# A change to a kernel

A Trainium2 kernel in raw Bass. Each change is traced through the code before it is run; then its result is given, and at the end why.

## The inputs

From the reference program:

~~~python
kernel_name = 'mk_recurrent_d2_jaxref_r8_4bae57'
~~~

The reference program's inputs, by name, type and shape:

~~~text
L0_attn_x: float32 [16, 512, 128]
L0_attn_Wq: float32 [128, 1024]
L0_attn_Wkv: float32 [128, 64]
L0_attn_null_kv: float32 [64]
L0_attn_Wout: float32 [1024, 128]
L0_ffn_w_gate: int32 [384, 128]
L0_ffn_w_up: int32 [384, 128]
L0_ffn_w_down: int32 [128, 384]
L1_attn_W_qkv: float32 [128, 384]
L1_attn_b_qkv: float32 [384]
L1_attn_W_proj: float32 [128, 128]
L1_attn_b_proj: float32 [128]
L1_ffn_Win: float32 [128, 64]
L1_ffn_bin_: float32 [64]
L1_ffn_W1: float32 [64, 16]
L1_ffn_b1: float32 [64, 16]
L1_ffn_W2: float32 [64, 16]
L1_ffn_b2: float32 [64]
L1_ffn_Wout: float32 [64, 128]
L1_ffn_bout: float32 [128]
~~~

## The kernel

This version passes the check below. Parts that the changes do not touch are left out, as marked.

~~~python
from contextlib import ExitStack
import numpy as np
import concourse.bass as bass
from concourse import mybir
F32 = mybir.dt.float32
F32R = mybir.dt.float32r
BF16 = mybir.dt.bfloat16
I32 = mybir.dt.int32
ALU = mybir.AluOpType
ACT = mybir.ActivationFunctionType
P = 128
B, T, D = 16, 512, 128
NB = T // P
H = 16
NG = 4
GH = H // NG
D0 = 64
D1 = D // H
HID = 384
NHID = HID // P
M1, IN1 = 64, 16
NE = M1 * IN1 // P
EPS = 1e-5
CHAIN = (10, 15)
RING = 8
NEG = -1e30
DEQ = 1.0 / 127.0
RES = {}
_at = 0
for _name, _n in [("ident", P), ("wkv", P), ("vs", P), ("maskq", T), ("maskk", P), ("onehot", NG * 32), ("lowmask", 2),
                  ("bqk", 2 * NG), ("bqk_low", 2 * NG), ("wv", P), ("bv", P), ("wp", P), ("bp", P), ("win", P),
                  ("bin", 1), ("w1", NE), ("b1", NE), ("w2", NE * 32), ("b2", 1), ("wo1", P), ("bout", P)]:
    RES[_name] = (_at, _at + _n)
    _at += _n
NRES = _at
STG = {"wq": (0, 1024), "qk": (1024, 2048), "sel": (2048, 3072), "exp": (3072, 4096)}
NSTG = 4096
ST2 = {"nullsel": (0, 1024), "null": (1024, 1088)}
NST2 = 1088
KOFF = (0, 512, 896, 1152)
SPANS = [(slice(P * kb, P * kb + P), slice(P * kb, T), slice(*o)) for kb, o in enumerate(((0, 512), (0, 384), (0, 256), (256, 512)))]
def kw(kb):
    return T - P * kb
ROOM = {"ln0": 2, "nx0": 1, "xt0": 2, "kv": 1, "vs": 1, "prep0": 2, "sm0": 0.42, "st0": 0.6, "gate": 1, "up": 1,
        "down": 3, "max0": 0.7, "mt0": 0.5, "av0": 1.2, "den": 0.88, "denc": 1, "lt": 3, "rt": 2.8, "norm": 2,
        "out0": 1, "ln1": 1.5, "nx1": 3, "xt1": 3, "prep1": 3, "v1": 2.4, "s1": 2, "ex": 1, "con": 1, "ffo": 2,
        "sm1": 2, "st1": 2, "max1": 0.6, "mt1": 1, "av1": 1, "tr": 1, "att": 2, "proj": 2}
UNTIL = 0.97
def room(stp):
    return ROOM[stp[0]] if stp[0] in ROOM else ROOM[f"{stp[0]}{stp[1]}"]
def width(stp):
    return (1, GH)[stp[1]] if stp[0] in ("st", "sm") else 0
def units(layer, *heads):
    return [(kind, layer, h, u) for u in range(3) for kind, h in heads]
def spread_over(a, b, until):
    at = []
    for which, steps, end in ((0, a, 1), (1, b, until)):
        t, total = 0, sum(room(stp) for stp in steps)
        for stp in steps:
            at.append((t / total * end, which, len(at), stp))
            t += room(stp)
    return [stp for *_, stp in sorted(at)]
def first_half():
    s = [("ln", 0), ("nx", 0), ("xt", 0), ("kv",), ("prep0", 0), ("prep0", 1), ("vs",), ("gate", 0), ("up", 0)]
    s += units(0, ("sm", 0))
    s += units(0, ("sm", 1)) + [("gate", 1), ("up", 1)] + units(0, ("sm", 2)) + [("gate", 2)] + units(0, ("sm", 3))
    s += [("max", 0, 0), ("up", 2), ("prep0", 2), ("mt", 0, 0), ("down",)]
    for g in range(NG):
        h, p, more = GH * g, GH * g // 2, g + 1 < NG
        a = units(0, ("st", h), ("st", h + 1)) + [("av0", p, 0), ("av0", p, 1)] + units(0, ("st", h + 2), ("st", h + 3))
        if more:
            b = [("prep0", p + 3)] + units(0, ("sm", h + 4)) + units(0, ("sm", h + 5))
            a = spread_over(a, b + units(0, ("sm", h + 6)) + units(0, ("sm", h + 7)), 1) + [("max", 0, g + 1)]
        s += a + [("av0", p + 1, 0), ("av0", p + 1, 1)]
        if more:
            s += [("mt", 0, g + 1)]
        if g + 2 < NG:
            s += [("prep0", p + 4)]
        s += [("den", g)]
    return s + [("denc",)]
def second_half():
    s = [("lt",), ("rt",), ("norm", 0)]
    for p in range(1, H // 2):
        s += [("norm", p), ("out0", p - 1)]
    s += [("out0", H // 2 - 1), ("ln", 1), ("nx", 1), ("xt", 1)]
    s += [("prep1", 0), ("v1",), ("s1",), ("ex", 0), ("ex", 1), ("sm", 1, 0, 0)]
    s += [("ex", 2), ("ex", 3), ("sm", 1, 0, 1), ("con", 0), ("ex", 4), ("ex", 5)]
    s += [("sm", 1, 0, 2), ("ex", 6), ("ex", 7)]
    s += [("max", 1, 0), ("con", 1), ("mt", 1, 0), ("prep1", 1), ("ffo",)]
    for g in range(NG):
        n, more = g + 1, g + 1 < NG
        if more:
            s += [("st", 1, g, 0), ("sm", 1, n, 0), ("sm", 1, n, 1), ("st", 1, g, 1), ("sm", 1, n, 2)]
            s += [("max", 1, n), ("st", 1, g, 2), ("mt", 1, n)]
        else:
            s += [("st", 1, g, 0), ("st", 1, g, 1), ("st", 1, g, 2)]
        if g + 2 < NG:
# ... lines 98 to 100 left out
def merged(first, second):
    order = spread_over(first, second, UNTIL)
    kept = []
    while order:
        stp = order.pop(0)
        kept.append(stp)
        if stp[0] in ("av0", "av1") and stp[2] == 0:
# ... lines 108 to 115 left out
    order = kept
    for one, other in ((("lt",), ("gate", 0)), (("out0", H // 2 - 1), ("down",)), (("out0", H // 2 - 1), ("den", 0)),
                       (("down",), ("ex", 0)), (("vs",), ("xt", 1)), (("xt", 0), ("nx", 1)), (("nx", 0), ("ln", 1)),
                       (("lt",), ("max", 0, 0)), (("proj",), ("denc",))):
        assert order.index(one) < order.index(other), (one, other)
    return order
SUMS = 7
def bank_plan(steps):
    uses, order = [0] * 8, {}
    turn = 0
    def take(name, bank=None):
        nonlocal turn
        if bank is None:
            bank, turn = turn % 7, turn + 1
        order[name] = (bank, uses[bank])
        uses[bank] += 1
    for st in steps:
        kind = st[0]
        if kind in ("st", "sm") and st[1] == 1:
            for j in range(GH):
                take(st + (j,))
        elif kind in ("st", "sm"):
            take(st)
        elif kind == "prep1":
            take(("prep1", "q", st[1]))
            take(("prep1", "k", st[1]))
        elif kind in ("den", "out0"):
            if st[1] == 0:
                take((kind,), SUMS)
        elif kind in ("av0", "av1"):
            if st[2] == 0:
                take(st[:2])
        elif kind not in ("ln", "nx", "max", "denc"):
            take(st)
    return order, uses
class Trip:
    def __init__(self, steps, full, banks, bank_filled, bank_drained):
        self.steps = steps
        self.unit, self.uses = bank_plan(steps)
        self.full, self.banks, self.bank_filled, self.bank_drained = full, banks, bank_filled, bank_drained
        self.missing = [0] * 8
    def _before(self, i, b):
        return 0 if isinstance(i, int) and i == 0 else i * self.full[b] - self.missing[b]
    def _plan(self, name):
        return self.unit[name[0] if isinstance(name[0], tuple) else name]
    def has(self, *name):
        return name in self.unit
    def bank(self, *name):
        return self.banks[self._plan(name)[0]]
    def filled(self, *name):
        return self.bank_filled[self._plan(name)[0]]
    def drained(self, *name):
        return self.bank_drained[self._plan(name)[0]]
    def nth(self, i, *name):
        b, k = self._plan(name)
        return self._before(i, b) + (k + 1)
    def after(self, i, *name):
        b, k = self._plan(name)
        return self._before(i, b) + (k + 2)
    def distinct(self, own, *names):
        last = {}
        for name in names:
            b, k = self.unit[name]
            if b != (self.unit[own][0] if own else None) and k >= self.unit[last.get(b, name)][1]:
                last[b] = name
        return last.values()
    def earlier(self, i, b):
        return self._before(i, b) + 1
def two_layers(nc, x_d, res_d, stg_d, st2_d, wout_d, wg_d, wu_d, wd_d, out_d):
    with ExitStack() as ctx:
        def sb(name, shape, dt=F32):
            return ctx.enter_context(nc.sbuf_tensor(name, shape, dt))
        def sem(name):
            return ctx.enter_context(nc.semaphore(name))
# ... lines 190 to 206 left out
        k_lead, k_rest = sb("k_lead", [P, T], F32R), sb("k_rest", [P, 2, T], F32R)
        v0, s_null = sb("v0", [P, NB, D0]), sb("s_null", [P, H, NB])
        q_rest, cut1 = sb("q_rest", [P, 2, T], F32R), sb("cut1", [P, T], F32R)
        q_two, q_max = sb("q_two", [P, RING, T], F32R), sb("q_max", [P, RING, T], F32R)
# ... lines 211 to 228 left out
        banks = [ctx.enter_context(nc.psum_tensor(f"bank{n}", [P, T], F32)) for n in range(8)]
# ... lines 230 to 232 left out
        def R(name):
            return res[:, RES[name][0]:RES[name][1]]
        ident = R("ident")
        counts = {}
        def counting(name, per, half=0, step=1, base=0):
            s = sem(name)
            counts[s.name] = per, half, step, base
            return s
        def count(i, s, n):
            per, half, step, base = counts[s.name]
            return i * (per * step) + (n + base - half * per) * step
# ... lines 244 to 251 left out
        lead_made = counting("lead0_made", 2 + H // 2), counting("lead1_made", 2 + 2 * NG, 1)
        parts_made = counting("parts0_made", NG), counting("parts1_made", NG, 1)
        q_top = [counting(f"q_top{n}", 5 * H // 8, 0, 16) for n in range(4)]
        q_rows = counting("q_rows", H, 0, 16)
# ... lines 256 to 261 left out
        passed = sem("passed")
# ... lines 263 to 268 left out
        for trip in trips:
            trip.missing = [n - k for n, k in zip(full, trips[0].uses)]
        lead_of = {}
# ... lines 272 to 278 left out
        def _(sp):
# ... lines 280 to 290 left out
            def trip_sp(i, trip):
                bank, filled, drained, nth, after, earlier = trip.bank, trip.filled, trip.drained, trip.nth, trip.after, trip.earlier
                for stp in trip.steps:
# ... lines 294 to 298 left out
                    elif kind == "lt":
                        sp.wait_ge(out_stored, count(i, out_stored, 0))
                        sp.sem_inc(passed, 1)
                        sp.dma_start(x1_t[:], xv[i - 1]).then_inc(x_reloaded, 16)
                    elif kind == "prep0":
                        p = stp[1]
                        r, made = 2 * p % RING, q_top[p % 4]
                        rest = q_rest[:, p % 2, :].bitcast(F32)
                        up, low = slice(0, D0), slice(D0, P)
                        sp.wait_ge(lead_made[0], count(i, lead_made[0], lead_of[stp]))
                        sp.sem_inc(passed, 1)
                        sp.dma_start(q_two[up, r, :].bitcast(F32), q_max[up, r, :].bitcast(F32)).then_inc(made, 16)
                        sp.dma_start(q_two[low, r + 1, :].bitcast(F32), q_max[low, r, :].bitcast(F32)).then_inc(made, 16)
                        sp.wait_ge(drained(stp), after(i, stp))
                        sp.sem_inc(passed, 1)
                        sp.dma_start(q_two[low, r, :].bitcast(F32), rest[up]).then_inc(made, 16)
                        sp.dma_start(q_two[up, r + 1, :].bitcast(F32), rest[low]).then_inc(made, 16)
                        sp.dma_start(q_max[low, r + 1, :].bitcast(F32), q_max[low, r, :].bitcast(F32)).then_inc(made, 16)
                    elif kind == "mt":
                        layer, g = stp[1:]
                        src = max_t[layer][:, g % 2, :].bitcast(F32)
                        sp.wait_ge(drained(stp), after(i, stp))
                        sp.sem_inc(passed, 1)
                        if layer == 0:
                            for j in range(GH):
                                r, top = (GH * g + j) % RING, (0 if j % 2 else D0)
                                sp.dma_start(q_max[top:top + 2, r, :].bitcast(F32), src[8 * j:8 * j + 8]).then_inc(q_rows, 16)
                        else:
                            for j in range(GH):
                                sp.dma_start(q1_st[32 * j + 24:32 * j + 26, g % 2, :].bitcast(F32),
                                             src[8 * j:8 * j + 8]).then_inc(q1_rows, 16)
                    elif kind == "proj":
                        sp.wait_ge(out_made, count(i, out_made, 1))
                        sp.sem_inc(passed, 1)
                        sp.dma_start(ov[i - 1], x1_t[:]).then_inc(out_stored, 16)
            trip_sp(0, trips[0])
            with sp.Fori(1, B) as i:
                trip_sp(i, trips[1])
            trip_sp(B, trips[2])
            sp.wait_ge(out_stored, 16 * (B + 1))
            sp.wait_ge(x_loaded, 16 * (B + 1))
        @block.gpsimd
        def _(pool):
            ones = v1[:, :, 0:H * (D1 + 1)].rearrange("p n (h c) -> p n h c", h=H)[:, :, :, D1]
            for b in range(8):
                pool.sem_inc(bank_drained[b], 1)
            pool.sem_inc(out_stored, 16)
            nc.gpsimd.memset(half_neg[:], -0.5).then_inc(setup_g, 1)
            nc.gpsimd.memset(q_max[:].bitcast(F32), 0.0).then_inc(setup_g, 1)
            nc.gpsimd.memset(k_rest[:].bitcast(F32), 0.0).then_inc(setup_g, 1)
            nc.gpsimd.memset(rt_in[:], 0.0).then_inc(setup_g, 1)
            nc.gpsimd.memset(v1[:], 0.0).then_inc(setup_g, 1)
            pool.wait_ge(setup_g, 5)
            nc.gpsimd.memset(k_rest[D0:D0 + 2, 0, :].bitcast(F32), -1.0).then_inc(setup_g, 1)
            pool.wait_ge(setup_g, 6)
            nc.gpsimd.memset(k_rest[0:2, 1, :].bitcast(F32), -1.0).then_inc(setup_g, 1)
# ... lines 355 to 357 left out
            def rstd_of(i, layer):
                pool.wait_ge(var_made[layer], count(i, var_made[layer], 1))
                nc.gpsimd.tensor_tensor(rstd[:], var_e[:], half_neg[:], ALU.pow).then_inc(rstd_made[layer], 1)
# ... lines 361 to 367 left out
        def _(act):
            def copy(out, in_):
                return nc.scalar.activation(out, in_, ACT.Copy)
# ... lines 371 to 373 left out
            def trip_act(i, trip):
                bank, filled, drained, nth, after, earlier = trip.bank, trip.filled, trip.drained, trip.nth, trip.after, trip.earlier
                for stp in trip.steps:
                    kind = stp[0]
                    if kind == "xt":
                        act.wait_ge(filled(stp), nth(i, stp))
                        ps = bank(stp)
                        copy(xf[:], ps[:])
                        copy(x_lead[stp[1]][:], ps[:]).then_inc(lead_made[stp[1]], 1)
                    elif kind == "kv":
                        act.wait_ge(filled(stp), nth(i, stp))
                        ps = bank(stp)
                        copy(k_lead[:], ps[:]).then_inc(lead_made[0], 1)
                    elif kind == "prep0":
                        act.wait_ge(filled(stp), nth(i, stp))
                        ps = bank(stp)
                        copy(q_max[:, 2 * stp[1] % RING, :], ps[:]).then_inc(lead_made[0], 1)
                    elif kind == "prep1":
                        g = stp[1]
                        for n, which in enumerate("qk"):
                            act.wait_ge(filled("prep1", which, g), nth(i, "prep1", which, g))
                            ps = bank("prep1", which, g)
                            if n == 1:
                                act.wait_ge(drained("prep1", "q", g), after(i, "prep1", "q", g))
                            elif g >= 1:
                                act.wait_ge(drained("prep1", "k", g - 1), after(i, "prep1", "k", g - 1))
                            nc.scalar.activation(cut1[:], ps[:], ACT.Identity,
                                                 scale=R("lowmask")[:, n:n + 1],
                                                 bias=R("bqk_low")[:, NG * n + g:NG * n + g + 1]).then_inc(lead_made[1], 1)
                    elif kind == "mt":
                        layer, g = stp[1:]
# ... lines 405 to 407 left out
                        if layer == 0:
# ... lines 409 to 411 left out
                            nc.scalar.activation(p_null[:, GH * g:GH * g + GH, :], p_arg[:, GH * g:GH * g + GH, :],
                                                                  ACT.Exp, scale=D0 ** -0.5).then_inc(p_null_made, 1)
                    elif kind == "st" and stp[1] == 0:
                        h, u = stp[2:]
# ... lines 416 to 420 left out
                        nc.scalar.activation(probs[0][:, h % GH, a:b], ps[:, 0:b - a], ACT.Exp,
                                             scale=float(D0) ** -0.5).then_inc(drained(stp), 1)
                    elif kind == "st":
                        g, u = stp[2:]
                        if u == 0 and g >= 1:
                            act.wait_ge(filled("av1", g - 1), nth(i, "av1", g - 1))
                        a, b = ((0, 512), (512, 896), (896, 1280))[u]
                        for j in range(GH):
# ... lines 429 to 433 left out
                    elif kind == "gate":
                        act.wait_ge(filled(stp), nth(i, stp))
                        ps = bank(stp)
                        if stp[1] >= 1:
                            act.wait_ge(drained("gate", stp[1] - 1), after(i, "gate", stp[1] - 1))
                        nc.scalar.activation(th[:], ps[:], ACT.Tanh, scale=0.5).then_inc(th_made[0], 1)
                    elif kind == "down":
# ... lines 441 to 443 left out
                    elif kind == "av0" and stp[2] == 1:
                        p = stp[1]
                        act.wait_ge(filled("av0", p), nth(i, "av0", p))
                        copy(o0[:, p, :], bank("av0", p)[:]).then_inc(drained("av0", p), 1)
                    elif kind == "denc":
                        if trip.has("proj"):
# ... lines 450 to 458 left out
                    elif kind == "s1":
                        act.wait_ge(filled(stp), nth(i, stp))
                        ps = bank(stp)
                        act.wait_ge(drained("prep1", "k", 0), after(i, "prep1", "k", 0))
                        nc.scalar.activation(s_parts, ps[:], ACT.Identity, bias=R("bin")).then_inc(lead_made[1], 1)
                    elif kind == "ex":
                        n = stp[1]
# ... lines 466 to 477 left out
                    elif kind == "av1" and stp[2] == 1:
                        g = stp[1]
                        act.wait_ge(filled("av1", g), nth(i, "av1", g))
                        copy(o1[:, g, :], bank("av1", g)[:]).then_inc(drained("av1", g), 1)
                    elif kind == "att":
                        act.wait_ge(filled(stp), nth(i, stp))
# ... lines 484 to 490 left out
        def _(dve):
# ... lines 492 to 494 left out
            def setup(ins):
                nonlocal n
                n += 1
                ins.then_inc(setup_b, 1)
                dve.wait_ge(setup_b, n)
            def stg(name):
                return stage[:, STG[name][0]:STG[name][1]]
            def cut_weights(lead, rest, full):
                setup(v.tensor_copy(lead, full))
                setup(v.tensor_tensor(rest, full, lead.bitcast(F32), ALU.subtract))
# ... lines 505 to 513 left out
                setup(v.tensor_reduce(R("vs")[:, D0 + h:D0 + h + 1], gated0[:, 0:D0], mybir.AxisListType.X, ALU.add))
# ... lines 515 to 523 left out
            def trip_dve(i, trip):
                bank, filled, drained, nth, after, earlier = trip.bank, trip.filled, trip.drained, trip.nth, trip.after, trip.earlier
                chained = [iter(range(1, n + 1)) for n in CHAIN]
                for stp in trip.steps:
# ... lines 528 to 551 left out
                    elif kind == "xt":
                        dve.wait_ge(lead_made[stp[1]], count(i, lead_made[stp[1]], lead_of[stp]))
                        ps = bank(stp)
                        v.tensor_tensor(x_rest[stp[1]][:], ps[:], x_lead[stp[1]][:].bitcast(F32),
                                        ALU.subtract).then_inc(drained(stp), 1)
                    elif kind == "kv":
                        dve.wait_ge(lead_made[0], count(i, lead_made[0], lead_of[stp]))
                        ps = bank(stp)
                        v.tensor_tensor(k_rest[0:D0, 0, :], ps[0:D0, :], k_lead[0:D0, :].bitcast(F32), ALU.subtract)
                        v.tensor_tensor(k_rest[D0:P, 1, :], ps[D0:P, :], k_lead[D0:P, :].bitcast(F32),
                                        ALU.subtract).then_inc(drained(stp), 1)
                    elif kind == "vs":
                        dve.wait_ge(filled(stp), nth(i, stp))
                        ps = bank(stp)[:].rearrange("p (n c) -> p n c", n=NB)
                        v.tensor_copy(v0[:], ps[:, :, 0:D0])
                        v.tensor_copy(s_null[:].rearrange("p h n -> p n h"), ps[:, :, D0:D0 + H]).then_inc(drained(stp), 1)
                    elif kind == "prep0":
                        p = stp[1]
                        dve.wait_ge(lead_made[0], count(i, lead_made[0], lead_of[stp]))
                        if p >= 2:
                            dve.wait_ge(q_top[p % 4 - 2], count(i, q_top[p % 4 - 2], 5 * ((p - 2) // 4 + 1)))
                        v.tensor_tensor(q_rest[:, p % 2, :], bank(stp)[:], q_max[:, 2 * p % RING, :].bitcast(F32),
                                        ALU.subtract).then_inc(drained(stp), 1)
                    elif kind == "prep1":
                        g = stp[1]
                        if g >= 2:
                            dve.wait_ge(drained("st", 1, g - 2, 2, GH - 1), after(i, "st", 1, g - 2, 2, GH - 1))
                        for n, (which, dst) in enumerate((("q", q1_st[:, g % 2, :]), ("k", k1_st[:, g % 2, :]))):
                            dve.wait_ge(lead_made[1], count(i, lead_made[1], lead_of[stp] - 1 + n))
                            v.scalar_tensor_tensor(dst, bank("prep1", which, g)[:], R("bqk")[:, NG * n + g:NG * n + g + 1],
                                                   cut1[:].bitcast(F32), ALU.add, ALU.subtract).then_inc(drained("prep1", which, g), 1)
                    elif kind == "sm":
                        layer, n, u = stp[1:]
                        for name, h in [(stp, n)] if layer == 0 else [(stp + (j,), GH * n + j) for j in range(GH)]:
                            dve.wait_ge(filled(name), nth(i, name))
                            ps = bank(name)
                            dve.sem_inc(passed, 1)
                            for qb in ((3,), (2, 0), (1,))[u]:
                                w, at = P * (qb + 1), (P if qb == 2 else 0)
                                last = v.tensor_tensor_reduce(ps[:, at:at + w], ps[:, at:at + w], R("maskq")[:, T - w:T], 1.0, -3e38,
                                                              ALU.add, ALU.max, rowmax[layer][:, h % GH, qb:qb + 1])
                            last.then_inc(drained(name), 1)
                    elif kind == "max":
                        layer, g = stp[1:]
                        name = ("sm", 0, GH * g + 3, 2) if layer == 0 else ("sm", 1, g, 2, GH - 1)
                        dve.wait_ge(drained(*name), after(i, *name))
                        if layer == 0:
                            sn = s_null[:, GH * g:GH * g + GH, :]
                            v.tensor_tensor(rowmax[layer][:], rowmax[layer][:], sn, ALU.max).then_inc(dve_chain[layer], 1)
                            dve.wait_ge(dve_chain[layer], count(i, dve_chain[layer], next(chained[layer])))
                            v.tensor_tensor(p_arg[:, GH * g:GH * g + GH, :], sn, rowmax[layer][:],
                                            ALU.subtract).then_inc(p_arg_made, 1)
                        mp = max_parts[layer][:, g % 2, :].rearrange("p (h c n) -> p h c n", c=2, h=GH)
                        lead, rest = mp[:, :, 0], mp[:, :, 1]
                        v.tensor_copy(lead.bitcast(F32R), rowmax[layer][:]).then_inc(dve_chain[layer], 1)
                        dve.wait_ge(dve_chain[layer], count(i, dve_chain[layer], next(chained[layer])))
                        v.tensor_tensor(rest, rowmax[layer][:], lead, ALU.subtract).then_inc(parts_made[layer], 1)
                    elif kind == "gate":
                        dve.wait_ge(th_made[0], count(i, th_made[0], stp[1] + 1))
                        if stp[1] >= 1:
                            dve.wait_ge(drained("up", stp[1] - 1), after(i, "up", stp[1] - 1))
                        ps = bank(stp)
                        v.scalar_tensor_tensor(hg[:], th[:], 1.0, ps[:], ALU.add, ALU.mult).then_inc(drained(stp), 1)
                    elif kind == "up":
                        dve.wait_ge(filled(stp), nth(i, stp))
                        ps = bank(stp)
                        dve.wait_ge(drained("gate", stp[1]), after(i, "gate", stp[1]))
                        v.tensor_tensor(hidden[:, stp[1], :], ps[:], hg[:], ALU.mult).then_inc(drained(stp), 1)
                    elif kind == "down":
# ... lines 621 to 664 left out
                    elif kind == "s1":
                        dve.wait_ge(lead_made[1], count(i, lead_made[1], lead_of[stp]))
                        ps = bank(stp)
                        v.scalar_tensor_tensor(s_parts[M1:P, :], ps[M1:P, :], R("bin")[M1:P], s_parts[M1:P, :].bitcast(F32),
# ... lines 669 to 710 left out
        def _(pe):
# ... lines 712 to 718 left out
            def trip_pe(i, trip):
                bank, filled, drained, nth, after, earlier = trip.bank, trip.filled, trip.drained, trip.nth, trip.after, trip.earlier
                def three(ps, w_lead, w_rest, x_l, x_r):
                    mm(ps, w_lead, x_l, start=True, stop=False)
                    mm(ps, w_rest, x_l, start=False, stop=False)
                    return mm(ps, w_lead, x_r, start=False, stop=True)
                def masked(ps, u):
                    if u < 2:
                        mm(ps[:, 0:P], maskk_b[:], ident_b[:], start=True, stop=False, skip_group_check=True)
                    else:
                        both_diag = ps[:].rearrange("p (n c) -> p n c", n=2)[:, :, 0:P]
                        mm(both_diag, maskk_b[:], ident_b[:].unsqueeze(1).broadcast_to([P, 2, P]), start=True, stop=False,
                           skip_group_check=True)
                def queries(q, qs):
                    return q[:, qs] if qs.stop - qs.start > P else q[:, qs].unsqueeze(1).broadcast_to([q.shape[0], 2, P])
                for stp in trip.steps:
# ... lines 735 to 742 left out
                    elif kind == "kv":
# ... lines 744 to 746 left out
                        ps = bank(stp)
                        mm(ps[:], R("wkv"), xf[:], start=True, stop=True).then_inc(filled(stp), 1)
                    elif kind == "vs":
                        pe.wait_ge(drained(stp), nth(i, stp))
                        ps = bank(stp)
                        for n in range(NB):
                            last = mm(ps[:, P * n:P * n + P], xf[:, P * n:P * n + P], R("vs"), start=True, stop=True)
                        last.then_inc(filled(stp), 1)
                    elif kind == "prep0":
                        h = stp[1]
                        pe.wait_ge(drained(stp), nth(i, stp))
                        three(bank(stp)[:], wq_lead[:, h], wq_rest[:, h], x_lead[0][:], x_rest[0][:]).then_inc(filled(stp), 1)
                    elif kind == "prep1":
                        g = stp[1]
                        if g == 0:
                            for name in trip.distinct(("prep1", "q", g), ("xt", 1)):
                                pe.wait_ge(drained(name), after(i, name))
                        for n, which in enumerate("qk"):
                            name = ("prep1", which, g)
                            pe.wait_ge(drained(name), nth(i, name))
                            three(bank(name)[:], qk_lead[:, n, g], qk_rest[:, n, g], x_lead[1][:],
                                  x_rest[1][:]).then_inc(filled(name), 1)
                    elif kind == "sm" and stp[1] == 0:
                        h, u = stp[2:]
                        if h == 0 and u == 0:
                            pe.wait_ge(drained("kv"), after(i, "kv"))
                        if h % 2 == 0 and u == 0:
                            p = h // 2
                            pe.wait_ge(q_top[p % 4], count(i, q_top[p % 4], 5 * (p // 4 + 1)))
                        pe.wait_ge(drained(stp), nth(i, stp))
                        ps = bank(stp)
                        for qb in ((3,), (0, 2), (1,))[u]:
                            w, at = P * max(qb + 1, 2), (P if qb == 2 else 0)
                            last = mm(ps[:, at:at + w], q_two[:, h % RING, P * qb:P * qb + P], k_lead[:, 0:w], start=True, stop=True)
                        last.then_inc(filled(stp), 1)
                    elif kind == "sm":
                        g, u = stp[2:]
                        pe.wait_ge(drained("prep1", "k", g), after(i, "prep1", "k", g))
                        for m, qb in enumerate(((3,), (0, 2), (1,))[u]):
                            w, at = P * max(qb + 1, 2), (P if qb == 2 else 0)
                            for j in range(GH):
                                name = stp + (j,)
                                if m == 0:
                                    pe.wait_ge(drained(name), nth(i, name))
                                rows = slice(32 * j, 32 * j + 32)
                                last = mm(bank(name)[:, at:at + w], q1_st[rows, g % 2, P * qb:P * qb + P], k1_st[rows, g % 2, 0:w],
                                          start=True, stop=True)
                                if qb in (3, 2, 1):
                                    last.then_inc(filled(name), 1)
                    elif kind == "mt":
                        layer, g = stp[1:]
                        pe.wait_ge(parts_made[layer], count(i, parts_made[layer], g + 1))
                        pe.wait_ge(drained(stp), nth(i, stp))
                        ps = bank(stp)
                        nc.tensor.transpose(ps[0:2 * GH * NB, 0:P], max_parts[layer][:, g % 2, :], ident).then_inc(filled(stp), 1)
                    elif kind == "st" and stp[1] == 0:
                        h, u = stp[2:]
                        if h % GH == 0 and u == 0:
                            pe.wait_ge(q_rows, count(i, q_rows, GH * (h // GH + 1)))
                        pe.wait_ge(drained(stp), nth(i, stp))
                        ps = bank(stp)
                        masked(ps, u)
                        for kb in ((0,), (1,), (2, 3))[u]:
                            ks, qs, o = SPANS[kb]
                            mm(ps[:, o], k_lead[:, ks], queries(q_two[:, h % RING], qs), start=False, stop=False, skip_group_check=True)
                            last = mm(ps[:, o], k_rest[:, h % 2, ks], queries(q_max[:, h % RING], qs), start=False, stop=True,
                                      skip_group_check=True)
                        last.then_inc(filled(stp), 1)
                    elif kind == "st":
                        g, u = stp[2:]
                        if u == 0:
                            pe.wait_ge(q1_rows, count(i, q1_rows, GH * (g + 1)))
                        for j in range(GH):
# ... lines 820 to 822 left out
                        for kb in ((0,), (1,), (2, 3))[u]:
                            ks, qs, o = SPANS[kb]
                            for j in range(GH):
                                rows = slice(32 * j, 32 * j + 32)
                                last = mm(bank(stp + (j,))[:, o], k1_st[rows, g % 2, ks], queries(q1_st[rows, g % 2], qs),
                                          start=False, stop=True, skip_group_check=True)
                                if kb != 2:
                                    last.then_inc(filled(stp + (j,)), 1)
                    elif kind == "gate" or kind == "up":
                        n = 0 if kind == "gate" else 1
                        pe.wait_ge(drained(stp), nth(i, stp))
                        three(bank(stp)[:], wgu_lead[:, n, stp[1]], wgu_rest[:, n, stp[1]], x_lead[0][:],
                              x_rest[0][:]).then_inc(filled(stp), 1)
                    elif kind == "down":
                        for name in trip.distinct(stp, ("up", NHID - 1)):
                            pe.wait_ge(drained(name), after(i, name))
                        pe.wait_ge(drained(stp), nth(i, stp))
                        ps = bank(stp)
                        for n in range(NB):
                            for c in range(NHID):
                                last = mm(ps[:, P * n:P * n + P], hidden[:, c, P * n:P * n + P], wdown[:, c], start=c == 0,
                                          stop=c == NHID - 1)
                        last.then_inc(filled(stp), 1)
                    elif kind == "av0":
                        p, part = stp[1:]
                        if p == 0 and part == 0:
                            for name in trip.distinct(("av0", p), ("vs",)):
                                pe.wait_ge(drained(name), after(i, name))
                        if part == 0:
                            pe.wait_ge(drained("st", 0, 2 * p + 1, 2), after(i, "st", 0, 2 * p + 1, 2))
                            pe.wait_ge(drained("av0", p), nth(i, "av0", p))
                        ps = bank("av0", p)
                        for kb in ((0, 3), (1, 2))[part]:
                            for c in range(2):
                                pr = probs[0][:, (2 * p + c) % GH, KOFF[kb]:KOFF[kb] + kw(kb)]
                                last = mm(ps[D0 * c:D0 * c + D0, P * kb:T], v0[:, kb, :], pr, start=kb == 0, stop=kb == 2,
                                          skip_group_check=True)
                        if part == 1:
                            last.then_inc(filled("av0", p), 1)
                    elif kind == "den":
                        g = stp[1]
                        if g == 0:
                            pe.wait_ge(drained("den"), nth(i, "den"))
                        ps = bank("den")
                        for kb in range(NB):
                            for j in range(GH):
                                pr = probs[0][:, j, KOFF[kb]:KOFF[kb] + kw(kb)]
                                last = mm(ps[32 * j:32 * j + 32, P * kb:T], R("onehot")[:, 32 * g:32 * g + 32], pr,
                                          start=kb == 0 and g == 0, stop=kb == NB - 1 and g == NG - 1, skip_group_check=True)
                        last.then_inc(probs_used, 1)
                        if g == NG - 1:
# ... lines 874 to 889 left out
                    elif kind == "norm":
# ... lines 891 to 893 left out
                        pe.wait_ge(drained(stp), nth(i, stp))
                        mm(bank(stp)[:], sel[:, stp[1]], rt_r[:], start=True, stop=True).then_inc(filled(stp), 1)
                    elif kind == "out0":
                        p = stp[1]
# ... lines 898 to 914 left out
                    elif kind == "s1":
                        pe.wait_ge(drained(stp), nth(i, stp))
                        mm(bank(stp)[:], R("win"), xf[:], start=True, stop=True).then_inc(filled(stp), 1)
                    elif kind == "ex":
                        if stp[1] == 0:
                            for name in trip.distinct(stp, ("s1",)):
                                pe.wait_ge(drained(name), after(i, name))
                        pe.wait_ge(drained(stp), nth(i, stp))
                        mm(bank(stp)[:], spread[:, stp[1]], s_parts, start=True, stop=True).then_inc(filled(stp), 1)
                    elif kind == "con":
                        half = stp[1]
                        pe.wait_ge(drained(stp), nth(i, stp))
                        for name in trip.distinct(stp, ("ex", 4 * half + 2), ("ex", 4 * half + 3)):
                            pe.wait_ge(drained(name), after(i, name))
                        for n in range(4 * half, 4 * half + 4):
                            j = n % 4
                            last = mm(bank(stp)[32 * j:32 * j + 32, :], R("w2")[:, 32 * n:32 * n + 32], pieces[:, j, :],
                                      start=True, stop=True, skip_group_check=True)
                        last.then_inc(filled(stp), 1)
                    elif kind == "ffo":
                        for name in trip.distinct(stp, ("con", 1)):
                            pe.wait_ge(drained(name), after(i, name))
                        pe.wait_ge(drained(stp), nth(i, stp))
                        ps = bank(stp)
                        for n in range(NB):
                            last = mm(ps[:, P * n:P * n + P], g1[:, P * n:P * n + P], R("wo1"), start=True, stop=True)
                        last.then_inc(filled(stp), 1)
                    elif kind == "av1":
                        g, part = stp[1:]
                        if g == 0 and part == 0:
                            for name in trip.distinct(("av1", g), ("v1",)):
                                pe.wait_ge(drained(name), after(i, name))
                        if part == 0:
                            pe.wait_ge(drained("st", 1, g, 2, GH - 1), after(i, "st", 1, g, 2, GH - 1))
                            pe.wait_ge(drained("av1", g), nth(i, "av1", g))
                        ps = bank("av1", g)
                        for kb in ((0, 3), (1, 2))[part]:
                            for j in range(GH):
                                at = (D1 + 1) * (GH * g + j)
                                pr = probs[1][:, j, KOFF[kb]:KOFF[kb] + kw(kb)]
                                last = mm(ps[32 * j:32 * j + 32, P * kb:T], v1[:, kb, at:at + 32], pr, start=kb == 0,
                                          stop=kb == 2, skip_group_check=True)
                        if part == 1:
                            last.then_inc(filled("av1", g), 1)
                    elif kind == "tr":
                        n = stp[1]
                        if n == 0:
                            for name in trip.distinct(stp, ("av1", NG - 1)):
                                pe.wait_ge(drained(name), after(i, name))
                        pe.wait_ge(drained(stp), nth(i, stp))
# ... lines 965 to 988 left out
def kernel(L0_attn_x, L0_attn_Wq, L0_attn_Wkv, L0_attn_null_kv, L0_attn_Wout, L0_ffn_w_gate, L0_ffn_w_up, L0_ffn_w_down,
# ... lines 990 to 995 left out
    rows = lambda v: np.broadcast_to(a(v).reshape(1, -1), (P, a(v).size))
# ... lines 997 to 1015 left out
    vs = np.zeros((P, P), f)
# ... lines 1017 to 1041 left out
    two = lambda v: np.concatenate([v, v], axis=1)
# ... lines 1043 to 1061 left out
    aps = [nc.dram_tensor(f"{n}_dram", v.shape, mybir.dt.from_np(v.dtype), kind="ExternalInput").ap() for n, v in arrays.items()]
    out = nc.dram_tensor("out", (B, T, D), F32, kind="ExternalOutput").ap()
# ... lines 1064 to 1067 left out
~~~

## The check

Each version is built for the chip and then run in the instruction-level simulator with its race detector on. The run must end, and the outputs must be finite and agree with the reference within bounds. A version can fail by a data race, a semaphore race, a deadlock, NaN or inf, wrong values, a read of memory that it has not written, or a refusal by the build. The simulator fills memory that was never written with NaN and refuses most reads of bytes that still belong to an earlier tile.

## Change 1, to the kernel above

~~~diff
--- before.py
+++ after.py
@@ -41,7 +41,7 @@
 SPANS = [(slice(P * kb, P * kb + P), slice(P * kb, T), slice(*o)) for kb, o in enumerate(((0, 512), (0, 384), (0, 256), (256, 512)))]
 def kw(kb):
     return T - P * kb
-ROOM = {"ln0": 2, "nx0": 1, "xt0": 2, "kv": 1, "vs": 1, "prep0": 2, "sm0": 0.42, "st0": 0.6, "gate": 1, "up": 1,
+ROOM = {"ln0": 2, "nx0": 1, "xt0": 2, "kv": 1, "vs": 1, "prep0": 2, "sm0": 0.84, "st0": 0.6, "gate": 1, "up": 1,
         "down": 3, "max0": 0.7, "mt0": 0.5, "av0": 1.2, "den": 0.88, "denc": 1, "lt": 3, "rt": 2.8, "norm": 2,
         "out0": 1, "ln1": 1.5, "nx1": 3, "xt1": 3, "prep1": 3, "v1": 2.4, "s1": 2, "ex": 1, "con": 1, "ffo": 2,
         "sm1": 2, "st1": 2, "max1": 0.6, "mt1": 1, "av1": 1, "tr": 1, "att": 2, "proj": 2}
@@ -49,7 +49,9 @@
 def room(stp):
     return ROOM[stp[0]] if stp[0] in ROOM else ROOM[f"{stp[0]}{stp[1]}"]
 def width(stp):
-    return (1, GH)[stp[1]] if stp[0] in ("st", "sm") else 0
+    if stp[0] not in ("st", "sm"):
+        return 0
+    return GH if stp[1] == 1 else 2 if stp[0] == "sm" else 1
 def units(layer, *heads):
     return [(kind, layer, h, u) for u in range(3) for kind, h in heads]
 def spread_over(a, b, until):
@@ -62,15 +64,14 @@
     return [stp for *_, stp in sorted(at)]
 def first_half():
     s = [("ln", 0), ("nx", 0), ("xt", 0), ("kv",), ("prep0", 0), ("prep0", 1), ("vs",), ("gate", 0), ("up", 0)]
-    s += units(0, ("sm", 0))
-    s += units(0, ("sm", 1)) + [("gate", 1), ("up", 1)] + units(0, ("sm", 2)) + [("gate", 2)] + units(0, ("sm", 3))
+    s += units(0, ("sm", 0)) + [("gate", 1), ("up", 1)] + units(0, ("sm", 1))[:2] + [("gate", 2)] + units(0, ("sm", 1))[2:]
     s += [("max", 0, 0), ("up", 2), ("prep0", 2), ("mt", 0, 0), ("down",)]
     for g in range(NG):
         h, p, more = GH * g, GH * g // 2, g + 1 < NG
         a = units(0, ("st", h), ("st", h + 1)) + [("av0", p, 0), ("av0", p, 1)] + units(0, ("st", h + 2), ("st", h + 3))
         if more:
-            b = [("prep0", p + 3)] + units(0, ("sm", h + 4)) + units(0, ("sm", h + 5))
-            a = spread_over(a, b + units(0, ("sm", h + 6)) + units(0, ("sm", h + 7)), 1) + [("max", 0, g + 1)]
+            b = [("prep0", p + 3)] + units(0, ("sm", p + 2)) + units(0, ("sm", p + 3))
+            a = spread_over(a, b, 1) + [("max", 0, g + 1)]
         s += a + [("av0", p + 1, 0), ("av0", p + 1, 1)]
         if more:
             s += [("mt", 0, g + 1)]
@@ -134,7 +135,10 @@
         if kind in ("st", "sm") and st[1] == 1:
             for j in range(GH):
                 take(st + (j,))
-        elif kind in ("st", "sm"):
+        elif kind == "sm":
+            for c in range(2):
+                take(st + (c,))
+        elif kind == "st":
             take(st)
         elif kind == "prep1":
             take(("prep1", "q", st[1]))
@@ -582,7 +586,7 @@
                                                    cut1[:].bitcast(F32), ALU.add, ALU.subtract).then_inc(drained("prep1", which, g), 1)
                     elif kind == "sm":
                         layer, n, u = stp[1:]
-                        for name, h in [(stp, n)] if layer == 0 else [(stp + (j,), GH * n + j) for j in range(GH)]:
+                        for name, h in [(stp + (c,), (2, GH)[layer] * n + c) for c in range((2, GH)[layer])]:
                             dve.wait_ge(filled(name), nth(i, name))
                             ps = bank(name)
                             dve.sem_inc(passed, 1)
@@ -593,7 +597,7 @@
                             last.then_inc(drained(name), 1)
                     elif kind == "max":
                         layer, g = stp[1:]
-                        name = ("sm", 0, GH * g + 3, 2) if layer == 0 else ("sm", 1, g, 2, GH - 1)
+                        name = ("sm", 0, 2 * g + 1, 2, 1) if layer == 0 else ("sm", 1, g, 2, GH - 1)
                         dve.wait_ge(drained(*name), after(i, *name))
                         if layer == 0:
                             sn = s_null[:, GH * g:GH * g + GH, :]
@@ -767,18 +771,22 @@
                             three(bank(name)[:], qk_lead[:, n, g], qk_rest[:, n, g], x_lead[1][:],
                                   x_rest[1][:]).then_inc(filled(name), 1)
                     elif kind == "sm" and stp[1] == 0:
-                        h, u = stp[2:]
-                        if h == 0 and u == 0:
+                        p, u = stp[2:]
+                        if p == 0 and u == 0:
                             pe.wait_ge(drained("kv"), after(i, "kv"))
-                        if h % 2 == 0 and u == 0:
-                            p = h // 2
-                            pe.wait_ge(q_top[p % 4], count(i, q_top[p % 4], 5 * (p // 4 + 1)))
-                        pe.wait_ge(drained(stp), nth(i, stp))
-                        ps = bank(stp)
-                        for qb in ((3,), (0, 2), (1,))[u]:
+                        if u == 0:
+                            pe.wait_ge(lead_made[0], count(i, lead_made[0], lead_of[("prep0", p)]))
+                        for m, qb in enumerate(((3,), (0, 2), (1,))[u]):
                             w, at = P * max(qb + 1, 2), (P if qb == 2 else 0)
-                            last = mm(ps[:, at:at + w], q_two[:, h % RING, P * qb:P * qb + P], k_lead[:, 0:w], start=True, stop=True)
-                        last.then_inc(filled(stp), 1)
+                            for c in range(2):
+                                name = stp + (c,)
+                                if m == 0:
+                                    pe.wait_ge(drained(name), nth(i, name))
+                                rows = slice(D0 * c, D0 * c + D0)
+                                last = mm(bank(name)[:, at:at + w], q_max[rows, 2 * p % RING, P * qb:P * qb + P], k_lead[rows, 0:w],
+                                          start=True, stop=True)
+                                if qb > 0:
+                                    last.then_inc(filled(name), 1)
                     elif kind == "sm":
                         g, u = stp[2:]
                         pe.wait_ge(drained("prep1", "k", g), after(i, "prep1", "k", g))
@@ -801,6 +809,8 @@
                         nc.tensor.transpose(ps[0:2 * GH * NB, 0:P], max_parts[layer][:, g % 2, :], ident).then_inc(filled(stp), 1)
                     elif kind == "st" and stp[1] == 0:
                         h, u = stp[2:]
+                        if h % 2 == 0 and u == 0:
+                            pe.wait_ge(q_top[h // 2 % 4], count(i, q_top[h // 2 % 4], 5 * (h // 8 + 1)))
                         if h % GH == 0 and u == 0:
                             pe.wait_ge(q_rows, count(i, q_rows, GH * (h // GH + 1)))
                         pe.wait_ge(drained(stp), nth(i, stp))
~~~

### Trace

1. Hunks in order.
- `ROOM["sm0"]` goes 0.42 to 0.84. `width` gives layer-0 `sm` 2, and this feeds scheduling only.
- `first_half` now names `sm` by head pair. Layer 0 had 48 steps and has 24.
- `bank_plan` takes two PSUM units per layer-0 `sm` step, `stp + (0,)` and `stp + (1,)`.
- DVE `sm` loops over c in 0..1. DVE `max` waits on `("sm", 0, 2*g+1, 2, 1)`.
- PE `sm` reads `q_max[rows, 2p % RING]` and `k_lead[rows]` instead of `q_two` and the full `k_lead`. Its `q_top` wait becomes a `lead_made[0]` wait.
- PE `st` gets the `q_top` wait.

2. Schedule. The total room is 48*0.42 = 20.16 before and 24*0.84 = 20.16 after. Group g uses pairs p+2, p+3 with p=2g: g=0 gives pairs 2,3, g=1 gives 4,5, g=2 gives 6,7. The start does pairs 0 and 1, and pair 1's units are split as `[:2]` and `[2:]`. All eight pairs appear once, each with u=0,1,2. The key of `("sm",0,p,u)` still has the fields that `room` reads. Part of `merged` is left out, so the exact interleave is not known.

3. Bank counts. Each c takes the next `turn % 7`, so the two units of a step sit in different banks. PE waits `drained(name), nth` at m=0 for each c. For u=0, qb=3 increments once. For u=1, qb=0 does not increment and qb=2 does. For u=2, qb=1 increments. That is one fill per unit, and DVE's `last.then_inc(drained(name), 1)` gives one drain. The counts agree with the plan.

4. Row tiles. Do rows 0..63 and 64..127 meet in one bank? c=0 and c=1 target different banks by step 3, and both matmuls of one c at u=1 use the same rows. The Trainium skill's PSUM page names different row tiles into one bank as the hazard; here the previous user of a bank has been drained before the new one starts. For u=1, qb=0 fills columns 0..255 and qb=2 starts anew over 128..511; DVE reads 128..511 and 0..127. Every column read is written. Operands start at partitions 0 and 64 on both sides, and the output spans 128 query rows. Closed.

5. Operand contents. Act writes all of `q_max[:, 2p % 8, :]` from the `prep0` bank: head 2p in rows 0..63, head 2p+1 in rows 64..127. This follows from the copies into `q_two[up, r]` and `q_two[low, r+1]`. `k_lead` must hold the key in both halves, as the old contraction of `q_two` (lead in one half, rest in the other) needed. So the new product is the leading part of q times k. The rest of q is missing from the row maximum.

6. Does that change the values? `rowmax` is subtracted both in `p_arg` and, through `max_parts`, in the scores. It is a common shift, so a slightly low maximum cancels in the division and cannot overflow the exponential. The `st` score still uses `q_two` and `k_rest`. No wrong value arises from this.

7. New wait of `sm`. `lead_of[("prep0", p)]` is the key that SP and DVE look up as `lead_of[stp]`. Only Act's copies shown increment `lead_made[0]`: `xt`, `kv` and eight `prep0`, ten per trip, matching `2 + H // 2`. `k_lead` is covered at p=0 by `drained("kv")`. The read in `sm` therefore follows its writer.

8. The moved `q_top` wait. `st` heads 0,2,4,6 wait 5 on `q_top[0..3]`; heads 8..14 wait 10. An even head's u=0 comes before the odd partner's u=0 in `units`. Could pair p+4 supply counts for pair p? `prep0` 4 follows group 0's `st` steps, and `prep0` 5 is in group 1, after pair 1's `st`. The reads of `q_two` and `q_max` in `st` are covered.

9. The old wait in `sm` had a second use: every `sm`, and thus `max` and `mt`, came after the five copies of its pair. Which copies read what `mt` overwrites? For p=1, r=2, SP issues
`sp.dma_start(q_two[low, r + 1, :]..., q_max[low, r, :]...)` and `sp.dma_start(q_max[low, r + 1, :]..., q_max[low, r, :]...)`. Both read partitions 64..127 of slot 2. `mt` of group 0 with j=2 has r=2 and top=64, and `sp.dma_start(q_max[top:top + 2, r, :]...)` writes partitions 64..65 of slot 2. The bytes overlap.

10. Is there another chain from these reads to that write? SP's `mt` waits only for `drained(stp)`. That goes back to the PE transpose, `parts_made[0]`, DVE `max`, the drains of `sm`, the PE `sm` matmuls, and now `lead_made[0]` alone. DVE `prep0` 2 waits `q_top[0]`, which concerns pair 0 only. The wait on `q_top[1]` is in DVE `prep0` 3, which `first_half` puts after `("mt", 0, 0)`. PE waits `q_top[1]` at `st` head 2, also after it. Nothing printed orders pair 1.

11. Middle case, group 1: pairs 2 and 3, slots 4 and 6. DVE waits `q_top[2]` at `prep0` 4, placed after `("mt", 0, 1)`, and `q_top[3]` at `prep0` 5. PE `st` of group 0 has waited only `q_top[0]` and `q_top[1]`. Last group, pairs 6 and 7: their `q_top` waits come at `st` heads 12 and 14, after `mt` 3. The gap repeats in every group.

12. Does sharing SP's queue close it? The Trainium skill's DMA page says that nothing orders DMAs across the 16 engines, and that completion is not FIFO per issuing engine. The 64-partition copy spreads over 16 engines, four partitions each, so partition 65 is on the first. `mt` writes two partitions from eight, so k=2 and partition 65 is on the second. Even the rule that earlier reads finish within one engine's queue does not cover this pair. The read and the write are unordered.

13. Other overlaps. Odd j writes `q_max[0:2, r]`, while the copy into slot r+1 touches rows 64..127, so these are disjoint. The `sm` reads of `q_max[low]` precede `mt` through `max`, which waits the group's last unit on DVE. A later `prep0` write of the slot follows PE's `st` in order. No cycle of waits appears, since `sm` now waits for less.

14. Forecast: the bank plan, counts and values hold. The fault expected first is the unordered pair on `q_max[64:66]`: `prep0` copies reading it and `mt` row copies writing it, once `sm` no longer waits `q_top`. In practice the copies would long be over, so only a checker that credits queue order or timing would let it through.

Verdict before the run: it fails with a data race (chance of passing: 15 in 100).

### Result

The version failed with a data race.

~~~text
RaceCondition: Single-core race (core 0)
WRITE(q_max) without proper synchronization with prior op READ(q_max) that updates q_top1 to 80, but this WRITE only waited on q_top1 >= 0. Both are SDMA packets (numbered per (queue, engine) ring, over the whole run, in the order their producers registered them): prior is packets on HWDGE queue of SP (qSPDynamicHW) engines 0,1,2,3,4,5,6,7,8,9,10,11,12,13,14,15 (#18 on engine 0); current is packets on HWDGE queue of SP (qSPDynamicHW) engines 0,1 (#26 on engine 0): the two DMAs spray these bytes over their engines differently (or the simulator does not know which engine moves which byte of one  [cut]
Prior Instruction I-80 :  SP DMACopy out=[dt.float32@q_max_set+263680:[[4096, 64], [1, 512]]] in=[dt.float32@q_max_set+263168:[[4096, 64], [1, 512]]] queue=qSPDynamicHW mode=Copy oob_is_err=True cce_op=AluOpType.bypass single_packet=False ant_dge_precooked=False  update:S[q_top1]+=16
Current Instruction I-94 :  SP DMACopy out=[dt.float32@q_max_set+263168:[[4096, 2], [128, 4], [1, 128]]] in=[dt.float32@max_t0_set+4096:[[256, 8], [1, 1], [1, 128]]] queue=qSPDynamicHW mode=Copy oob_is_err=True cce_op=AluOpType.bypass single_packet=False ant_dge_precooked=False  update:S[q_rows]+=16
~~~

## Trying a fix

Steps 9 to 12 found this fault. I-80 is pair 1's fifth copy, reading q_max[64:128, 2] and raising q_top1 to 80; I-94 is the j=2 row copy of mt 0, having waited only q_top1 >= 0. The message is cut. SP's mt must await both pairs' copies.

~~~diff
--- before.py
+++ after.py
@@ -323,4 +323,7 @@
                         src = max_t[layer][:, g % 2, :].bitcast(F32)
                         sp.wait_ge(drained(stp), after(i, stp))
+                        if layer == 0:
+                            for p in (2 * g, 2 * g + 1):
+                                sp.wait_ge(q_top[p % 4], count(i, q_top[p % 4], 5 * (p // 4 + 1)))
                         sp.sem_inc(passed, 1)
                         if layer == 0:
~~~

Both pairs' five copies are issued on SP before their group's mt, so the new waits can be met and order every reading copy before the row writes. Counts are 5 for groups 0 and 1 and 10 for groups 2 and 3. The next increments of each q_top come from prep0 p + 4, later on SP. The remaining risk is a second race hidden by this one, perhaps in left-out lines. Chance of passing: 85 in 100.

The patched version passed the check.

The pass confirms that the added waits order the row copies; it was not run on a chip. The patch cures the race and keeps the change: SP waits for the copies before the row copies of `mt`, and `sm` still does not. Pair 0's wait in group 0 repeats what `prep0` 2 carries. PE's `mt` could wait instead, so "SP's mt must" is too strong. "prep0 p + 4" fails for pairs 4 to 7, whose next increments are the next trip's `prep0` p - 4.

## Why change 1 failed

In the passing kernel, PE waited for `q_top[p % 4]` before each even head's `sm`. DVE `max`, the PE transpose and its drain followed, so SP's wait on `drained(stp)` carried the copies' completion. The Trainium skill's DMA page decides: nothing orders DMAs across the 16 engines. A chip could be harmed: a late read would carry max rows into `q_max` slot 3, or through the sibling copy into `q_two` (not run).

The trace in hindsight. Step 9 decided the case by asking what else the removed wait had protected, and it holds. Step 10 holds too: in group 0 pair 1 is exposed and pair 0 is not, since SP's earlier `prep0` 2 drain wait already carries `q_top[0]`. Step 12 explained why the shared queue does not help; its placing of partition 65 within the copy rested on an assumed split. Step 11's later groups are not reported by the message. The patched version leaves the lead-only product, the two-bank plan and the moved `st` wait alone, so its pass supports steps 3 to 8, without testing any one of them alone. Step 7 rested on the left-out filling of `lead_of`. No second fault showed.

To carry over. When a semaphore wait moves to a later step because its reader no longer needs the data, list every later access that relied on it, directly or through other engines, including DMA writes over bytes that the awaited copies read. Issue from the same queue does not replace that wait, except for a write after an earlier read where one ring, that is one queue of one DMA engine, carries both for the bytes in question.
